# A change to a kernel

A Trainium2 kernel in raw Bass. Each change is traced through the code before it is run; then its result is given, and at the end why.

## The inputs

The reference program's inputs, by name, type and shape:

~~~text
x: float32 [16, 100, 512]
ctx_1024: float32 [16, 361, 256]
L0_xattn_Wq: float32 [512, 2048]
L0_xattn_Wk: float32 [256, 2048]
L0_xattn_Wv: float32 [256, 2048]
L0_xattn_Wo: float32 [2048, 512]
L0_xattn_gq: float32 [128]
L0_xattn_gk: float32 [128]
L0_ffn_w_gate: float32 [2048, 512]
L0_ffn_w_up: float32 [2048, 512]
L0_ffn_w_down: float32 [512, 2048]
~~~

## The kernel

This version passes the check below. Parts that the changes do not touch are left out, as marked.

~~~python
import concourse.bass as bass
from concourse import mybir
from contextlib import ExitStack
F32 = mybir.dt.float32
F32R = mybir.dt.float32r
BF16 = mybir.dt.bfloat16
FP8 = mybir.dt.float8e4
ALU = mybir.AluOpType
ACT = mybir.ActivationFunctionType
AX = mybir.AxisListType
P = 128
B, SQ, DIM = 16, 100, 512
SK, CD = 361, 256
H, D = 16, 128
INNER = H * D
FF = 2048
T = B * SQ
# ... lines 18 to 20 left out
DC, CC, FC = DIM // P, CD // P, FF // P
HG = 4
NG = H // HG
KW = [121, 120, 120]
KO = [0, 121, 241]
QS = 4
GB = 4
GT = GB * SQ
G = B // GB
LAST_B = B - 1
MAGIC = 1.5 * 2.0 ** 23
WC = 4
HB, HC = 256, 2
NB = FF // DIM
# ... lines 35 to 41 stand in the diff
    o_dram = nc.dram_tensor("o_dram", [H, D, T], F32, kind="Internal").ap()
    wt_dram = nc.dram_tensor("wt_dram", [3 * WC, P, FF // 2], BF16, kind="Internal").ap()
    with ExitStack() as top:
        def sbt(ctx, name, shape, dt=F32):
            return ctx.enter_context(nc.sbuf_tensor(name, shape, dt))
        def sem(name):
            return top.enter_context(nc.semaphore(name))
        d_q = [sem(f"d1_q{i}") for i in range(QS)]
        d_o = [sem(f"d2_o{i}") for i in range(2)]
# ... lines 51 to 53 left out
        ident = sbt(top, "ident", [P, P])
# ... lines 55 to 58 left out
        o_in = sbt(top, "o_in", [P, H, TT])
        wk_hi = sbt(top, "wk_hi", [P, CC, INNER], F32R)
        wk_lo = sbt(top, "wk_lo", [P, CC, INNER], F32R)
        wo_first = [w[:].rearrange("p c n -> p (c n)").rearrange("p (h n) -> p h n", n=DIM) for w in (wk_hi, wk_lo)]
        with ExitStack() as ctx:
# ... lines 64 to 74 left out
            queries(nc, sbt, sem, passed, weights, ident, rq_all, neg_half, asums, d_q, x, wq, wk, wv, gq, gk, w_ff,
                    ctxT, ctx_k, ident_in, q_dram)
            attention(nc, sbt, sem, passed, weights, ident, rq_all, neg_half, asums, w127, d_q, d_o, d_first, ctxT, ctx_k, w_ff,
                      q_dram, rk_dram, o_dram, o_in, wt_dram, wo, d_wo, wo_first)
        feed_forward(nc, sbt, sem, passed, ident, neg_half, w127, o_in, d_o, d_first, x, wo, d_wo, wo_first, had_in, o_dram,
# ... lines 80 to 84 left out
def apart(eng, passed):
    eng.sem_inc(passed, 1)
# ... lines 87 to 89 left out
def queries(nc, sbt, sem, passed, weights, ident, rq_all, neg_half, asums, d_q, x, wq, wk, wv, gq, gk, w_ff, ctxT,
# ... lines 91 to 95 left out
    with ExitStack() as ctx:
# ... lines 97 to 100 left out
        x_in = sb("x_in", [SQ, GB, DIM])
# ... lines 102 to 116 left out
        d_x = [s(f"d1_x{b}") for b in range(GB)]
# ... lines 118 to 139 left out
        sp_passed, pe_passed, dve_passed = (passed[e] for e in ("sp", "pe", "dve"))
# ... lines 141 to 145 left out
        def _(sp):
            xg = x.rearrange("(b q) n -> q b n", q=SQ)
            for b in range(GB):
                sp.dma_start(x_in[:, b, :], xg[:, b, :]).then_inc(d_x[b], 16)
            sp.dma_start(ident[:], ident_in).then_inc(d_id, 16)
# ... lines 151 to 156 left out
            def load_ff(g, c):
                src = w_ff[bass.ds(held(sp, g - 1), 1), c].rearrange("a p n -> p (a n)")
                sp.wait_ge(used[c % 2], held(sp, g * 2 + (1 + c // 2)))
                apart(sp, sp_passed)
                sp.dma_start(stage[:, c % 2, :], src).then_inc(d_st[c % 2], 16)
            for i in range(4):
                load_piece(i)
            def group(g, last):
                for h in range(H):
                    if h == 1 and not last:
                        nxt = held(sp, (g + 1) * GB)
                        sp.wait_ge(v_xn, nxt)
                        for b in range(GB):
                            sp.dma_start(x_in[:, b, :], xg[:, bass.ds(held(sp, nxt + b), 1), :].rearrange("q a n -> q (a n)")
                                         ).then_inc(d_x[b], 16)
                    dst = q_dram[bass.ds(held(sp, g * GB), GB), :, h, :].rearrange("b d q -> d b q")
                    sp.wait_ge(a_q, held(sp, g * H + h + 1))
                    sp.dma_start(dst, q_out[:, h % QS, :].rearrange("p (b q) -> p b q", q=SQ)).then_inc(d_q[h % QS], 16)
# ... lines 175 to 192 left out
        def _(pool):
# ... lines 194 to 204 left out
            def rms(g, part):
                pool.wait_ge(v_rq, g + 1)
                query_factors(nc, rq_all, neg_half, g, part).then_inc(g_rq, 1)
# ... lines 208 to 219 left out
        def _(pe):
            def busy(bank, w, m, count):
                for _ in range(count):
                    nc.tensor.matmul(bank[:, 0:m.shape[-1]], w, m, start=True, stop=True)
# ... lines 224 to 226 left out
            def transposes(g):
                if due(g * DC):
                    pe.wait_ge(v_xlo, g * DC)
# ... lines 230 to 251 left out
            def group(g, first, last_group):
                for h in range(H):
# ... lines 254 to 262 left out
                    for c in range(DC):
                        if h == 0:
                            pe.wait_ge(v_xlo, g * DC + c + 1)
# ... lines 266 to 290 left out
        def _(act):
# ... lines 292 to 294 left out
            def split(i):
                act.wait_ge(d_st[i % 2], 16 * (i // 2 + 1))
                nc.scalar.activation(pieces[i][1], staged(i), ACT.Copy).then_inc(a_whi, 1)
            def split_first(k):
                act.wait_ge(d_st[0], 16)
                nc.scalar.activation(pieces[0][1][:, :, halves[k]], staged(0)[:, :, halves[k]], ACT.Copy).then_inc((a_first, a_whi)[k], 1)
# ... lines 301 to 421 left out
def attention(nc, sbt, sem, passed, weights, ident, rq_all, neg_half, asums, w127, d_stored, d_o, d_first, ctxT, ctx_k, w_ff,
# ... lines 423 to 428 left out
    with ExitStack() as ctx:
# ... lines 430 to 475 left out
        def real(i, count):
            return not isinstance(i, int) or 0 <= i < count
# ... lines 478 to 498 left out
        def _(sp):
            def load_q(u, b, j):
                src = q_dram[bass.ds(held(sp, b), 1), :, j * HG:(j + 1) * HG, :].rearrange("a d h q -> d (a h) q")
# ... lines 502 to 504 left out
            def load_cT(b):
                b = held(sp, b)
                src = ctxT[bass.ds(b, 1)].rearrange("a (c p) k -> p (a c) k", p=P)
# ... lines 508 to 510 left out
            def load_cK(b):
                b = held(sp, b)
                src = [ctx_k[bass.ds(b, 1), KO[i]:KO[i] + KW[i], :].rearrange("a k c -> k (a c)") for i in range(3)]
# ... lines 514 to 530 left out
            def store_o(u, b, j):
                tok = held(sp, b * SQ)
                dst = o_dram[j * HG:(j + 1) * HG, :, bass.ds(tok, SQ)].rearrange("h d t -> d h t")
# ... lines 534 to 565 left out
            def store_w(k, piece, j):
                cols = slice(j * DIM // 2, (j + 1) * DIM // 2)
                dst = wt_dram[bass.ds(held(sp, piece), 1), :, cols].rearrange("a p n -> p (a n)")
# ... lines 569 to 604 left out
        def _(pe):
            def keys(m, j, h, slot):
# ... lines 607 to 609 left out
                for c in range(CC):
                    col = (j * HG + h) * D
# ... lines 612 to 658 left out
            def values(u, j):
# ... lines 660 to 662 left out
                for h in range(HG):
                    col = (j * HG + h) * D
# ... lines 665 to 697 left out
        def _(act):
            def high_cT(b, slot):
# ... lines 700 to 702 left out
                nc.scalar.activation(cT_hi[:, slot, :, 0:SK], cT_in[:], ACT.Copy).then_inc(a_cT, 1)
            def high_cK(b, slot):
# ... lines 705 to 708 left out
                for i in range(3):
                    nc.scalar.activation(cK_hi[0:KW[i], slot, i, :], cK_in[0:KW[i], i, :], ACT.Copy).then_inc(a_cK, 1)
            def high_q(u, count, j):
# ... lines 712 to 714 left out
                nc.scalar.activation(q_hi[:, j % 2, :], q_in[:, j % 2, :], ACT.Copy).then_inc(a_q, 1)
# ... lines 716 to 737 left out
            def high_pT(pair, u, j, half):
# ... lines 739 to 742 left out
                nc.scalar.activation(two_heads(pT_hi, j, half), psP[0:KW[0], :, 0:3 * SQ].rearrange("p k (i q) -> p k i q", q=SQ),
                                     ACT.Copy).then_inc(a_pT, 1)
            def copy_z(u, j):
# ... lines 746 to 748 left out
                nc.scalar.activation(z[:, j % 2, 0, :], psZ[0][:, 0:UQ], ACT.Copy).then_inc(a_z, 1)
            def copy_o(u, count, j):
                act.wait_ge(p_v, u + 1)
                if due(count):
                    act.wait_ge(d_o[j % 2], count)
                nc.scalar.activation(o[:, j % 2, :], psNV[:, 0:UQ], ACT.Copy).then_inc(a_o, 1)
            def load_w(k, piece, j):
                piece = piece if isinstance(piece, int) else act.snap(piece)
                src = w_ff.rearrange("w c p n -> (w c) p n")[bass.ds(piece, 1), :, j * DIM:(j + 1) * DIM]
# ... lines 758 to 761 left out
                act.dma_start(w_in[:, j % 2, :], src.rearrange("a p n -> p (a n)")).then_inc(d_w[j % 2], 16)
# ... lines 763 to 793 left out
        def _(dve):
            nc.vector.memset(psP[:], 0.0).then_inc(v_zero, 1)
            dve.wait_ge(p_sum, 1)
            nc.vector.tensor_scalar(wsc[:], psZ[0][:, 0:3], 1.0 / (DIM * FF), EPS, ALU.mult, ALU.max).then_inc(v_mean, 1)
            dve.wait_ge(v_mean, 1)
            for w in range(3):
                for i, factor in enumerate((0.5, -0.5)):
                    nc.vector.tensor_scalar(bounds[:, w * WC:(w + 1) * WC, i], wsc[:, w:w + 1].to_broadcast([P, WC]), factor,
                                            None, ALU.mult).then_inc(v_bounds, 1)
            nc.vector.tensor_scalar(w127[:], wsc[:], 1.0 / 127.0, None, ALU.mult).then_inc(v_bounds, 1)
# ... lines 804 to 808 left out
            def round_w(k, piece, j):
# ... lines 810 to 818 left out
                nc.vector.scalar_tensor_tensor(w_out[:, j % 2, :], w_in[:, j % 2, :], bound[:, 0:1], below[:], ALU.is_gt,
                                               ALU.subtract, saturate=False).then_inc(v_wt, 1)
            def low_cT(b, slot):
                dve.wait_ge(a_cT, b)
                nc.vector.tensor_tensor(cT_lo[:, slot, :, 0:SK], cT_in[:], cT_hi[:, slot, :, 0:SK].bitcast(F32),
                                        ALU.subtract).then_inc(v_cT, 1)
# ... lines 825 to 830 left out
            def low_q(u, b, j):
                dve.wait_ge(a_q, u + 1)
                nc.vector.tensor_tensor(q_lo[:, j % 2, :], q_in[:, j % 2, :], q_hi[:, j % 2, :].bitcast(F32),
                                        ALU.subtract).then_inc(v_q, 1)
                nc.vector.tensor_copy(rq[:, j % 2, :], rq_all[:, bass.ds(b, 1), j * HG:(j + 1) * HG]
                                      .rearrange("p a h -> p (a h)")).then_inc(v_rq, 1)
            def low_k(m, j, h):
                dve.wait_ge(a_k, m + 1)
                nc.vector.tensor_tensor(k_lo[:, j, h, :], psK[h % 2][:, 0:SKP], k_hi[:, j, h, :].bitcast(F32),
                                        ALU.subtract).then_inc(v_klo, 1)
            def mean_squares(u):
# ... lines 842 to 844 left out
                nc.vector.tensor_scalar(ms[:], psNV[:, 0:SK], 1.0 / D, EPS, ALU.mult, ALU.add).then_inc(v_ms, 1)
            def low_pT(pair, j, half):
                dve.wait_ge(a_pT, pair + 1)
                nc.vector.tensor_tensor(two_heads(pT_lo, j, half), psP[0:KW[0], :, 0:3 * SQ].rearrange("p k (i q) -> p k i q", q=SQ),
                                        two_heads(pT_hi, j, half).bitcast(F32), ALU.subtract).then_inc(v_pT, 1)
# ... lines 850 to 866 left out
            def negate_max(n, j, h):
                k = slice(h % 2, h % 2 + 1)
                dve.wait_ge(v_max, n + 1)
                nc.vector.tensor_scalar(nb[:, k], mx[:, k], rq[:, j % 2, h:h + 1], -1.0, ALU.mult,
                                        ALU.mult).then_inc(v_nb, 1)
# ... lines 872 to 906 left out
def feed_forward(nc, sbt, sem, passed, ident, neg_half, w127, o_in, d_stored, d_first, x, wo, d_wo, wo_first, had_in, o_dram,
                 wt_dram, out):
    HF = FF // 2
    with ExitStack() as ctx:
        sb = lambda name, shape, dt=F32: sbt(ctx, name, shape, dt)
        s = sem
        HALF = H // 2
        wo_hi, wo_lo = (sb(n, [P, HALF, DIM], F32R) for n in ("wo_hi", "wo_lo"))
        wt = sb("wt", [P, 3, WC, FF], FP8)
        stage = sb("stage3", [P, 2, FF])
        had = sb("had", [P, HC, HB], F32R)
        o_hi, o_lo = sb("o_hi", [P, H, TT], F32R), sb("o_lo", [P, H, TT], F32R)
        x_in, xn, xr = (sb(n, [P, DIM]) for n in ("x_in3", "xn3", "xr"))
        x1 = sb("x1", [P, 3, DIM])
        st, mv, ve, rstd = sb("st3", [P, 6]), sb("mv3", [P, 2]), sb("ve3", [P, 1]), sb("rstd3", [P, 1])
        xT_hi, xT_lo = sb("xT3_hi", [P, DC, TT], F32R), sb("xT3_lo", [P, DC, TT], F32R)
        mx4 = sb("mx4", [P, NB])
        mx, am, rc, sq = (sb(n, [P, 2]) for n in ("mx3", "am3", "rc3", "sq3"))
        al, ald = sb("al", [P, 2]), sb("ald", [P, 1])
        mag1, mag2 = sb("mag1", [P, DIM]), sb("mag2", [P, FF])
        q1, q1T = sb("q1", [P, DIM], BF16), sb("q1T", [P, DC, TT], BF16)
        q2, q2T = sb("q2", [P, FF], BF16), sb("q2T", [P, FC, TT], BF16)
        sil = sb("sil", [P, 2, DIM])
        hid = stage[:, 0, :].rearrange("p (n j) -> p n j", j=DIM)
        half_rot = stage[:, 1, :].rearrange("p (n j) -> p n j", j=DIM)
        hT_hi, hT_lo = sb("hT_hi", [P, FC, TT], F32R), sb("hT_lo", [P, FC, TT], F32R)
        y = sb("y", [P, DIM])
        ident_b = sb("ident_b", [P, P], BF16)
        warm = sb("warm3", [P, 1])
        psB = ctx.enter_context(nc.psum_tensor("psB", [P, NB, DIM], F32))
        psA = ctx.enter_context(nc.psum_tensor("psA", [P, DIM], F32))
        psF = ctx.enter_context(nc.psum_tensor("psF", [P, DIM], F32))
        psT = [ctx.enter_context(nc.psum_tensor(f"psT{i}", [P, DIM], F32)) for i in range(2)]
        psTb = [t[:].bitcast(BF16) for t in psT]
        d_o, d_x, d_out = s("d3_o"), s("d3_x"), s("d3_out")
        d_q2T = [s("d3_q2T0"), s("d3_q2T1")]
        a_w, v_w, d_had, v_had, d_wt, v_ident, g_zero = s("a3_w"), s("v3_w"), s("d3_had"), s("v3_had"), s("d3_wt"), s("v3_ident"), s("g3_zero")
        a_o, v_o, g_o = s("a3_o"), s("v3_o"), s("g3_o")
        p_out, p_xT, p_rx, p_q1T, p_gu, p_hT, p_rh, p_down = (
            s(f"p3_{n}") for n in ("out", "xT", "rx", "q1T", "gu", "hT", "rh", "down"))
        v_x1, v_st, v_ag, v_ve, g_rs, v_xn, v_xr = (s(n) for n in ("v3_x1", "v3_st", "v3_ag", "v3_ve", "g3_rs", "v3_xn", "v3_xr"))
        a_xT, v_xT = s("a3_xT"), s("v3_xT")
        v_mx4 = s("v3_mx4")
        v_scale = [s(f"v3_scale{i}") for i in range(2)]
# ... lines 951 to 956 stand in the diff
        slots = [place[:, k * HF:(k + 1) * HF] for place in (stage[:, 0, :], mag2) for k in range(2)]
        NO, OH = 4, H // 4
        AHEAD = 6
        sp_passed, pool_passed, pe_passed, dve_passed = (passed[e] for e in ("sp", "pool", "pe", "dve"))
        block = ctx.enter_context(nc.Block())
        def real(t):
            return not isinstance(t, int) or 0 <= t < TILES
        def last_tile(t):
            return isinstance(t, int) and t == TILES - 1
        def pipeline(eng, step, reach):
            step(-2)
            step(-1)
            for i in range(0, TILES - reach):
                step(i)
            for i in range(TILES - reach, TILES):
                step(i)
# ... lines 973 to 1004 stand in the diff
            sp.dma_start(stage[:, 1, 0:HC * HB].rearrange("p (c n) -> p c n", c=HC), had_in.rearrange("(c p) n -> p c n", p=P)
                         ).then_inc(d_had, 16)
            for i in range(2):
                sp.wait_ge(d_stored[i], 16 * B * NG // 2)
            load_o(1, TT)
            for w in range(3):
                sp.dma_start(wt[:, w, :, :].bitcast(BF16), wt_dram[w * WC:(w + 1) * WC].rearrange("c p n -> p c n")
                             ).then_inc(d_wt, 16)
            load_x(1, TT)
            load_o(2, 2 * TT)
            load_x(2, 2 * TT)
            load_o(3, 3 * TT)
# ... lines 1017 to 1024 left out
            for i in range(1, TILES - 5):
                step(i)
            for i in range(TILES - 5, TILES):
                step(i)
            sp.wait_ge(d_out, 16 * TILES)
        @block.gpsimd
        def _(pool):
            nc.gpsimd.memset(x1[:], 0.0).then_inc(g_zero, 1)
# ... lines 1033 to 1036 left out
            def low_o(t):
                pool.wait_ge(a_o, t + NO)
                pool.wait_ge(v_xr, 2 * t)
                nc.gpsimd.tensor_tensor(o_lo[:], o_in[:], o_hi[:].bitcast(F32), op=ALU.subtract).then_inc(g_o, 1)
            def move_residuals(t):
                if due(t + 1):
                    pool.wait_ge(g_y, t + 1)
                pool.wait_ge(v_x1, min(t + 3, TILES) if isinstance(t, int) else t + 3)
                apart(pool, pool_passed)
                nc.gpsimd.tensor_copy(x1[:, 0, :], x1[:, 1, :]).then_inc(g_old, 1)
                pool.wait_ge(g_old, (t + 2) * 2 + 1)
                apart(pool, pool_passed)
                nc.gpsimd.tensor_copy(x1[:, 1, :], x1[:, 2, :]).then_inc(g_old, 1)
            def rotate_pair0(t):
                pool.wait_ge(v_h, t * NB + 2)
                if due(t * NB):
                    pool.wait_ge(p_hT, t * NB)
                src, dst = (r[:, 0:2, :].rearrange("p n (k j) -> p n k j", j=HB) for r in (hid, half_rot))
                for k, op in enumerate((ALU.add, ALU.subtract)):
                    nc.gpsimd.tensor_tensor(dst[:, :, k, :], src[:, :, 0, :], src[:, :, 1, :], op=op).then_inc(g_pair0, 1)
                pool.wait_ge(g_pair0, t * NB + 2)
                for b, op in enumerate((ALU.add, ALU.subtract)):
                    nc.gpsimd.tensor_tensor(hid[:, b, :], half_rot[:, 0, :], half_rot[:, 1, :], op=op).then_inc(g_pair0, 1)
            def rotate_across(t):
                pool.wait_ge(v_pair1, t * 6 + 6)
                pool.wait_ge(g_pair0, t * NB + NB)
                nc.gpsimd.tensor_tensor(half_rot[:, 2:4, :], hid[:, 0:2, :], hid[:, 2:4, :], op=ALU.subtract).then_inc(g_r2, 1)
            def result(t):
                pool.wait_ge(a_y, t + 1)
# ... lines 1066 to 1072 stand in the diff
                    inverse_deviation(i + 2)
                if real(i + 3) and not (isinstance(i, int) and i == -2):
                    low_o(i + 3)
                if not last_tile(i):
                    if real(i):
                        result(i)
                    move_residuals(i)
            pipeline(pool, step, 3)
        @block.tensor
        def _(pe):
            def out_proj(t, heads):
                if heads[0] == 0:
                    if not (isinstance(t, int) and t == 0):
# ... lines 1086 to 1090 left out
                for h in heads:
                    if isinstance(t, int) and t == 0 and h % 2 == 0:
# ... lines 1093 to 1095 left out
                    hi, lo = (a[:, h, :] if h < HALF else b[:, h - HALF, :] for a, b in zip(wo_first, (wo_hi, wo_lo)))
                    for i, (w, m) in enumerate(((o_hi, hi), (o_hi, lo), (o_lo, hi))):
# ... lines 1098 to 1106 left out
            def rotate_in(t):
                pe.wait_ge(v_xT, t + 1)
                if due(t):
                    pe.wait_ge(a_mag[0], t)
# ... lines 1111 to 1114 left out
                for k in range(DIM // HB):
                    for c in range(HC):
                        for m in (xT_hi, xT_lo):
                            last = nc.tensor.matmul(psF[:, k * HB:(k + 1) * HB], m[:, k * HC + c, :], had[:, c, :],
                                                    start=(c == 0 and m is xT_hi), stop=(c == HC - 1 and m is xT_lo))
                last.then_inc(p_rx, 1)
            def q1_T(t):
                pe.wait_ge(v_q[0], t + 1)
                if due(t * NB):
                    pe.wait_ge(v_hT, t * NB)
                for c in range(DC):
                    last = nc.tensor.transpose(psTb[1][:, c * P:(c + 1) * P], q1[:, c * P:(c + 1) * P], ident_b[:])
                last.then_inc(p_q1T, 1)
            def gate_up(t, j):
                if j == 0:
                    pe.wait_ge(a_q1T, t + 1)
                    if isinstance(t, int) and t == 0:
                        pe.wait_ge(d_wt, 48)
                if j < 2 and due(2 * t - 1 + j):
                    pe.wait_ge(a_mag[1], 2 * t - 1 + j)
                if due(t * NB + j - 1):
                    pe.wait_ge(v_h, t * NB + j - 1)
                apart(pe, pe_passed)
                for k in range(2):
                    for c in range(DC):
# ... lines 1140 to 1145 stand in the diff
                if n < 2:
                    pe.wait_ge(a_q1T, t + 1)
                else:
                    pe.wait_ge(v_hT, t * NB + n - 1)
                for c in range(DC):
                    last = nc.tensor.transpose(psT[n % 2][:, c * P:(c + 1) * P], half_rot[:, n, c * P:(c + 1) * P], ident[:])
                last.then_inc(p_hT, 1)
# ... lines 1153 to 1159 stand in the diff
                            last = nc.tensor.matmul(psB[:, n, k * HB:(k + 1) * HB], m[:, n * DC + k * HC + c, :], had[:, c, :],
                                                    start=(c == 0 and m is hT_hi), stop=(c == HC - 1 and m is hT_lo))
                last.then_inc(p_rh, 1)
            def down(t, k, rotated):
                if k == 0:
                    pe.wait_ge(a_mag[0], rotated)
                pe.wait_ge(d_q2T[k], t * 16 + 16)
                apart(pe, pe_passed)
                for i in range(k * FC // 2, (k + 1) * FC // 2):
                    last = nc.tensor.matmul(psF[:], q2T[:, i, :], wt[:, 2, i // WC, (i % WC) * DIM:(i % WC + 1) * DIM],
                                            start=(i == 0), stop=(i == FC - 1))
                if k == 1:
                    last.then_inc(p_down, 1)
            def busy(bank, count):
# ... lines 1174 to 1196 stand in the diff
                    rotate_hidden(i + 1, 0)
                    hidden_T(i + 1, 2)
                    rotate_hidden(i + 1, 1)
                    hidden_T(i + 1, 3)
                if isinstance(i, int) and i == -2:
                    busy(psT[0], 27)
                if real(i + 2):
                    norm_T(i + 2)
                if isinstance(i, int) and i == -2:
                    busy(psT[0], 5)
                if real(i + 1):
                    rotate_hidden(i + 1, 2)
                    rotate_hidden(i + 1, 3)
# ... lines 1210 to 1213 left out
                if isinstance(i, int) and i == TILES - 3:
                    busy(psA, 11)
                if real(i + 2):
                    q1_T(i + 2)
                if real(i + 3):
                    out_proj(i + 3, range(4, AHEAD))
            busy(psT[0], 6)
            pe.wait_ge(v_ident, 1)
            out_proj(0, range(0, AHEAD))
            pipeline(pe, step, 3)
# ... lines 1224 to 1230 stand in the diff
            def high_hT(t, n):
                act.wait_ge(p_hT, t * NB + n + 1)
                if n == 0:
                    if due(t * NB):
# ... lines 1235 to 1240 stand in the diff
                    act.wait_ge(p_rx, t)
                nc.scalar.activation(xT_hi[:].rearrange("p c t -> p (c t)"), psA[:], ACT.Copy).then_inc(a_xT, 1)
            def round1(t):
                act.wait_ge(v_scale[0], 5 * t + 4)
                if due(t):
                    act.wait_ge(v_q[0], t)
                nc.scalar.activation(mag1[:], psF[:], ACT.Copy, bias=MAGIC, scale=sq[:, 0:1]).then_inc(a_mag[0], 1)
            def round2(t, k):
                if k == 0:
                    act.wait_ge(v_scale[1], 5 * t + 4)
                    act.wait_ge(v_q[1], 2 * t)
                nc.scalar.activation(mag2[:, k * HF:(k + 1) * HF],
                                     psB[:, k * NB // 2:(k + 1) * NB // 2, :].rearrange("p n j -> p (n j)"), ACT.Copy,
                                     bias=MAGIC, scale=sq[:, 1:2]).then_inc(a_mag[1], 1)
            def copy_q1T(t):
                act.wait_ge(p_q1T, t + 1)
                if due(t * NB):
                    act.wait_ge(p_gu, t * NB)
                nc.scalar.activation(q1T[:].rearrange("p c t -> p (c t)"), psTb[1][:, 0:DIM], ACT.Copy).then_inc(a_q1T, 1)
            def scale_down(t):
                act.wait_ge(p_down, t + 1)
                act.wait_ge(d_out, t * 16)
                act.wait_ge(v_scale[1], 5 * t + 5)
                nc.scalar.activation(y[:], psF[:], ACT.Copy, scale=ald[:]).then_inc(a_y, 1)
            def silus(t, blocks):
                act.wait_ge(v_scale[0], 5 * t + 5)
                for j in blocks:
                    act.wait_ge(p_gu, t * NB + j + 1)
                    if due(t * NB + j - 1):
                        act.wait_ge(v_h, t * NB + j - 1)
                    nc.scalar.activation(sil[:, j % 2, :], psB[:, 2 * (j % 2), :], ACT.Silu, scale=al[:, 0:1]
                                         ).then_inc(a_sil, 1)
# ... lines 1273 to 1278 stand in the diff
                if real(i + 1):
                    high_hT(i + 1, 0)
                    high_hT(i + 1, 1)
                if real(i + 3) and not (isinstance(i, int) and i == -2):
                    high_o(i + 3)
                if real(i) and not last_tile(i):
                    scale_down(i)
                if real(i + 1):
# ... lines 1287 to 1292 left out
                if real(i + 1):
                    round2(i + 1, 0)
                if real(i + 2):
                    copy_q1T(i + 2)
                if real(i + 1):
                    round2(i + 1, 1)
            def high_wo(i):
                act.wait_ge(d_wo[i], 48)
                nc.scalar.activation(wo_hi[:, 2 * i:2 * i + 2, :].rearrange("p h n -> p (h n)"), slots[i], ACT.Copy
                                     ).then_inc(a_w, 1)
            act.wait_ge(d_first, 16)
            for k in range(NO):
                heads = slice(k * OH, (k + 1) * OH)
                nc.scalar.activation(o_hi[:, heads, :], o_in[:, heads, :], ACT.Copy).then_inc(a_o, 1)
# ... lines 1307 to 1311 left out
        def _(dve):
            nc.vector.tensor_copy(ident_b[:], ident[:]).then_inc(v_ident, 1)
            for k in range(NO):
                heads = slice(k * OH, (k + 1) * OH)
                dve.wait_ge(a_o, k + 1)
                nc.vector.tensor_tensor(o_lo[:, heads, :], o_in[:, heads, :], o_hi[:, heads, :].bitcast(F32),
                                        ALU.subtract).then_inc(v_o, 1)
            for i in range(PIECES):
                dve.wait_ge(a_w, i + 1)
                heads = slice(2 * i, 2 * i + 2)
                nc.vector.tensor_tensor(wo_lo[:, heads, :].rearrange("p h n -> p (h n)"), slots[i],
                                        wo_hi[:, heads, :].rearrange("p h n -> p (h n)").bitcast(F32),
                                        ALU.subtract).then_inc(v_w, 1)
            dve.wait_ge(v_w, PIECES)
            dve.wait_ge(d_had, 16)
            nc.vector.tensor_copy(had[:].rearrange("p c n -> p (c n)"), stage[:, 1, 0:HC * HB]).then_inc(v_had, 1)
            def low_hT(t, n):
                dve.wait_ge(a_hT, t * NB + n + 1)
                nc.vector.tensor_tensor(hT_lo[:, n * DC:(n + 1) * DC, :].rearrange("p c t -> p (c t)"), psT[n % 2][:],
                                        hT_hi[:, n * DC:(n + 1) * DC, :].rearrange("p c t -> p (c t)").bitcast(F32),
# ... lines 1332 to 1338 stand in the diff
                if due(t):
                    dve.wait_ge(v_xn, t)
                nc.vector.tensor_tensor(x1[:, 2, :], psA[:], x_in[:], ALU.add).then_inc(v_x1, 1)
                dve.wait_ge(v_x1, t + 1)
                nc.vector.bn_stats(st[:], x1[:, 2, :]).then_inc(v_st, 1)
                dve.wait_ge(v_st, t + 1)
                apart(dve, dve_passed)
                nc.vector.bn_aggr(mv[:], st[:]).then_inc(v_ag, 1)
                dve.wait_ge(v_ag, t + 1)
                nc.vector.tensor_scalar(ve[:], mv[:, 1:2], EPS, None, ALU.add).then_inc(v_ve, 1)
            def norm(t):
# ... lines 1350 to 1352 left out
                nc.vector.tensor_scalar(xn[:], x1[:, 2, :], mv[:, 0:1], rstd[:], ALU.subtract, ALU.mult).then_inc(v_xn, 1)
            def rotate_halves(t):
# ... lines 1355 to 1357 left out
                for k, op in enumerate((ALU.add, ALU.subtract)):
                    nc.vector.tensor_tensor(xr[:, k * HB:(k + 1) * HB], xn[:, 0:HB], xn[:, HB:], op).then_inc(v_xr, 1)
            def low_xT(t):
                dve.wait_ge(a_xT, t + 1)
                nc.vector.tensor_tensor(xT_lo[:].rearrange("p c t -> p (c t)"), psA[:],
                                        xT_hi[:].rearrange("p c t -> p (c t)").bitcast(F32), ALU.subtract).then_inc(v_xT, 1)
            def scales(i, t, peaks, n, factor, weight):
                c = slice(i, i + 1)
                norm_n = float(n) ** -0.5
                if due(t * (i + 1)):
                    dve.wait_ge(a_mag[i], t * (i + 1))
                nc.vector.tensor_reduce(mx[:, c], peaks, axis=AX.X, op=ALU.max, apply_absolute_value=True).then_inc(v_scale[i], 1)
                dve.wait_ge(v_scale[i], 5 * t + 1)
                nc.vector.tensor_scalar(am[:, c], mx[:, c], norm_n, EPS, ALU.mult, ALU.max).then_inc(v_scale[i], 1)
# ... lines 1372 to 1374 left out
                nc.vector.tensor_scalar(sq[:, c], rc[:, c], 127.0 * norm_n, None, ALU.mult).then_inc(v_scale[i], 1)
                nc.vector.tensor_scalar(factor, weight, am[:, c], None, ALU.mult).then_inc(v_scale[i], 1)
            def peak(t, n):
                dve.wait_ge(p_rh, t * NB + n + 1)
                if due(5 * t - 4):
                    dve.wait_ge(v_scale[1], 5 * t - 4)
                nc.vector.tensor_reduce(mx4[:, n:n + 1], psB[:, n, :], axis=AX.X, op=ALU.max,
                                        apply_absolute_value=True).then_inc(v_mx4, 1)
            def scales1(t):
                dve.wait_ge(p_rx, t + 1)
                if due(t * NB):
                    dve.wait_ge(a_sil, t * NB)
                if due(t * NB):
                    dve.wait_ge(v_h, t * NB)
                scales(0, t, psF[:], DIM, al[:], w127[:, 0:2])
            def scales2(t):
                dve.wait_ge(v_mx4, t * NB + NB)
                dve.wait_ge(a_y, t)
                scales(1, t, mx4[:], FF, ald[:], w127[:, 2:3])
            def to_int(q, mag, count):
                nc.vector.tensor_scalar(q, mag, MAGIC, 127.0, ALU.subtract, ALU.min).then_inc(count, 1)
            def ints1(t):
                dve.wait_ge(a_mag[0], t + 1)
                if due(t):
# ... lines 1399 to 1405 stand in the diff
                    to_int(q2[:, k * HF:(k + 1) * HF], mag2[:, k * HF:(k + 1) * HF], v_q[1])
            def hidden(t, j):
                dve.wait_ge(a_sil, t * NB + j + 1)
                if j == 0:
                    if due(t):
                        dve.wait_ge(v_r2, t)
                    if due(t):
                        dve.wait_ge(g_r2, t)
                nc.vector.scalar_tensor_tensor(hid[:, j, :], psB[:, 2 * (j % 2) + 1, :], al[:, 1:2], sil[:, j % 2, :],
                                               ALU.mult, ALU.mult).then_inc(v_h, 1)
            def rotate_within(t, n):
                dve.wait_ge(v_h, t * NB + n + 1)
                if due(t * NB):
                    dve.wait_ge(p_hT, t * NB)
                for k, op in enumerate((ALU.add, ALU.subtract)):
                    nc.vector.tensor_tensor(half_rot[:, n, k * HB:(k + 1) * HB], hid[:, n, 0:HB], hid[:, n, HB:], op
                                            ).then_inc(v_pair1, 1)
            def rotate_pair1(t):
                dve.wait_ge(v_pair1, t * 6 + 4)
                for b, op in enumerate((ALU.add, ALU.subtract)):
                    nc.vector.tensor_tensor(hid[:, 2 + b, :], half_rot[:, 2, :], half_rot[:, 3, :], op).then_inc(v_pair1, 1)
            def rotate_across(t):
# ... lines 1428 to 1442 stand in the diff
                    rotate_within(i + 1, 2)
                    hidden(i + 1, 3)
                    rotate_within(i + 1, 3)
                    rotate_pair1(i + 1)
                    rotate_across(i + 1)
                if real(i + 2):
                    residual(i + 2)
                if isinstance(i, int) and i == -2:
                    dve.wait_ge(a_o, NO + 1)
                    nc.vector.tensor_tensor(o_lo[:], o_in[:], o_hi[:].bitcast(F32), ALU.subtract).then_inc(v_o, 1)
# ... lines 1453 to 1457 left out
                if real(i + 1):
                    low_hT(i + 1, 1)
                    peak(i + 1, 0)
                    low_hT(i + 1, 2)
                    peak(i + 1, 1)
# ... lines 1463 to 1477 left out
def kernel(x, ctx_1024, L0_xattn_Wq, L0_xattn_Wk, L0_xattn_Wv, L0_xattn_Wo, L0_xattn_gq, L0_xattn_gk,
# ... lines 1479 to 1485 left out
    down = np.asarray(L0_ffn_w_down).T.reshape(4, 4, P, DIM).transpose(0, 2, 1, 3).reshape(4, P, FF)
# ... lines 1487 to 1502 left out
~~~

## The check

Each version is built for the chip and then run in the instruction-level simulator with its race detector on. The run must end, and the outputs must be finite and agree with the reference within bounds. A version can fail by a data race, a semaphore race, a deadlock, NaN or inf, wrong values, a read of memory that it has not written, or a refusal by the build. The simulator fills memory that was never written with NaN and refuses most reads of bytes that still belong to an earlier tile.

## Change 1, to the kernel above

~~~diff
--- before.py
+++ after.py
@@ -35,7 +35,8 @@
 TT = P
 QW32 = P // HG
 TILES = -(-T // TT)
-LAST_TOK = T - TT
+TH = T - (TILES - 1) * TT
+assert 2 * TH == TT
 def build(nc, x, ctxT, ctx_k, wq, wk, wv, wo, gq, gk, w_ff, ident_in, had_in, out):
     q_dram = nc.dram_tensor("q_dram", [B, D, H, SQ], F32, kind="Internal").ap()
     rk_dram = nc.dram_tensor("rk_dram", [2, HG * SK], F32, kind="Internal").ap()
@@ -951,6 +952,7 @@
         a_mag, v_q = ([s(f"{n}{i}") for i in range(2)] for n in ("a3_mag", "v3_q"))
         a_q1T, a_sil, v_h, g_pair0, v_pair1, v_r2, g_r2 = (s(n) for n in ("a3_q1T", "a3_sil", "v3_h", "g3_pair0", "v3_pair1",
                                                                                   "v3_r2", "g3_r2"))
+        v_cross, a_half = s("v3_cross"), s("a3_half")
         a_hT, v_hT, a_y, g_y, v_y, g_old = s("a3_hT"), s("v3_hT"), s("a3_y"), s("g3_y"), s("v3_y"), s("g3_old")
         PIECES = HALF // 2
         wo_v = wo.rearrange("(j h d) n -> j d h n", d=D, h=2)
@@ -973,32 +975,41 @@
         @block.sync
         def _(sp):
             def load_o(t, tok):
-                src = o_dram[:, :, bass.ds(tok, TT)].rearrange("h d t -> d h t")
+                src = o_dram[:, :, bass.ds(tok, TH if last_tile(t) else TT)].rearrange("h d t -> d h t")
                 sp.wait_ge(v_o, NO + min(t, 2) - 1 if isinstance(t, int) else NO + 1)
                 if due(t - 2):
                     sp.wait_ge(g_o, t - 2)
-                sp.dma_start(o_in[:], src).then_inc(d_o, 16)
+                if last_tile(t):
+                    for k in range(2):
+                        sp.dma_start(o_in[:, :, k * TH:(k + 1) * TH], src).then_inc(d_o, 16)
+                else:
+                    sp.dma_start(o_in[:], src).then_inc(d_o, 16)
             def load_x(t, tok):
-                src = x[bass.ds(tok, TT), :]
+                src = x[bass.ds(tok, TH if last_tile(t) else TT), :]
                 sp.wait_ge(v_x1, t)
-                sp.dma_start(x_in[:], src).then_inc(d_x, 16)
+                if last_tile(t):
+                    for k in range(2):
+                        sp.dma_start(x_in[k * TH:(k + 1) * TH, :], src).then_inc(d_x, 16)
+                else:
+                    sp.dma_start(x_in[:], src).then_inc(d_x, 16)
             def start(t):
-                return min(t * TT, LAST_TOK) if isinstance(t, int) else t * TT
+                return t * TT
             def turn_q2(t):
                 if due(t):
                     sp.wait_ge(p_down, held(sp, t))
-                for k in range(2):
+                for k in range(1 if last_tile(t) else 2):
                     sp.wait_ge(v_q[1], held(sp, t * 2 + (k + 1)))
                     apart(sp, sp_passed)
                     sp.dma_start_transpose(q2T[:, k * FC // 2:(k + 1) * FC // 2, :],
                                            q2[:, k * HF:(k + 1) * HF]).then_inc(d_q2T[k], 16)
             def store(t, tok):
-                dst = out[bass.ds(tok, TT), :]
+                dst = out[bass.ds(tok, TH if last_tile(t) else TT), :]
                 if last_tile(t):
-                    sp.wait_ge(v_y, 1)
+                    sp.wait_ge(v_y, 2)
+                    sp.dma_start(dst, y[0:TH, :]).then_inc(d_out, 16)
                 else:
                     sp.wait_ge(g_y, t + 1 if isinstance(t, int) else sp.snap(t + 1))
-                sp.dma_start(dst, y[:]).then_inc(d_out, 16)
+                    sp.dma_start(dst, y[:]).then_inc(d_out, 16)
             for i in range(PIECES):
                 sp.dma_start(slots[i].rearrange("p (h n) -> p h n", h=2), wo_v[PIECES + i]).then_inc(d_wo[i], 16)
             sp.dma_start(x_in[:], x[0:TT, :]).then_inc(d_x, 16)
@@ -1066,7 +1077,7 @@
                 pool.wait_ge(g_old, (t + 2) * 2)
                 nc.gpsimd.tensor_tensor(y[:], y[:], x1[:, 0, :], op=ALU.add).then_inc(g_y, 1)
             def step(i):
-                if real(i + 1):
+                if real(i + 1) and not last_tile(i + 1):
                     rotate_pair0(i + 1)
                     rotate_across(i + 1)
                 if real(i + 2):
@@ -1140,6 +1151,36 @@
                         last = nc.tensor.matmul(psB[:, 2 * (j % 2) + k, :], q1T[:, c, :],
                                                 wt[:, k, c, j * DIM:(j + 1) * DIM], start=(c == 0), stop=(c == DC - 1))
                 last.then_inc(p_gu, 1)
+            def gate_up_halves(t, j):
+                if j == 0:
+                    pe.wait_ge(a_q1T, t + 1)
+                pe.wait_ge(a_mag[1], 2 * t - 1 + j)
+                pe.wait_ge(v_h, t * NB + j - 1)
+                apart(pe, pe_passed)
+                for k in range(2):
+                    for c in range(DC):
+                        for g in range(2):
+                            col = (j + g * NB // 2) * DIM
+                            last = nc.tensor.matmul(psB[g * TH:(g + 1) * TH, 2 * j + k, :], q1T[:, c, g * TH:(g + 1) * TH],
+                                                    wt[:, k, c, col:col + DIM], start=(c == 0), stop=(c == DC - 1),
+                                                    tile_position=(0, g * TH))
+                last.then_inc(p_gu, 1)
+            def hidden_T_halves(t, n):
+                pe.wait_ge(v_pair1, t * 6 + 5 + n)
+                pe.wait_ge(a_q1T, t + 1)
+                for c in range(DC):
+                    last = nc.tensor.transpose(psT[n][:, c * P:(c + 1) * P], hid[:, n, c * P:(c + 1) * P], ident[:])
+                last.then_inc(p_hT, 1)
+            def down_halves(t):
+                pe.wait_ge(a_mag[0], TILES)
+                pe.wait_ge(d_q2T[0], t * 16 + 16)
+                for i in range(FC // 2):
+                    for g in range(2):
+                        chunk = i + g * FC // 2
+                        last = nc.tensor.matmul(psF[g * TH:(g + 1) * TH, :], q2T[:, i, g * TH:(g + 1) * TH],
+                                                wt[:, 2, chunk // WC, (chunk % WC) * DIM:(chunk % WC + 1) * DIM],
+                                                start=(i == 0), stop=(i == FC // 2 - 1), tile_position=(0, g * TH))
+                last.then_inc(p_down, 1)
             def hidden_T(t, n):
                 if n % 2 == 0:
                     pe.wait_ge(g_r2 if n else v_r2, t + 1)
@@ -1153,7 +1194,7 @@
             def rotate_hidden(t, n):
                 pe.wait_ge(v_hT, t * NB + n + 1)
                 if n == 0:
-                    pe.wait_ge(v_h, t * NB + NB)
+                    pe.wait_ge(v_h, t * NB + (NB // 2 if last_tile(t) else NB))
                 for k in range(DIM // HB):
                     for c in range(HC):
                         for m in (hT_hi, hT_lo):
@@ -1174,23 +1215,31 @@
                 for _ in range(count):
                     nc.tensor.matmul(bank[:], wo_first[0][:, 0, 0:P], wo_first[0][:, 0, :], start=True, stop=True)
             def step(i):
+                if i == TILES - 2:
+                    for j in range(NB // 2):
+                        gate_up_halves(i + 1, j)
+                    busy(psA, 7)
+                    down(i, 0, TILES)
+                    hidden_T_halves(i + 1, 0)
+                    hidden_T_halves(i + 1, 1)
+                    down(i, 1, TILES)
+                    for n in range(NB // 2):
+                        rotate_hidden(i + 1, n)
+                    return
+                if last_tile(i):
+                    busy(psA, 27)
+                    down_halves(i)
+                    return
                 front = i + 2 if not isinstance(i, int) else min(i + 2, TILES)
                 for j in range(NB):
                     if real(i + 1):
                         gate_up(i + 1, j)
                 if real(i + 2):
                     out_proj(i + 2, range(AHEAD, H))
-                late = isinstance(i, int) and i == TILES - 2
-                if late:
-                    down(i, 0, front)
-                    down(i, 1, front)
-                    busy(psA, 13)
                 if real(i + 1):
                     hidden_T(i + 1, 0)
                     hidden_T(i + 1, 1)
-                if isinstance(i, int) and i == TILES - 1:
-                    busy(psA, 27)
-                if real(i) and not late:
+                if real(i):
                     down(i, 0, front)
                     down(i, 1, front)
                 if real(i + 1):
@@ -1224,7 +1273,7 @@
         @block.scalar
         def _(act):
             def high_o(t):
-                act.wait_ge(d_o, t * 16)
+                act.wait_ge(d_o, t * 16 + (16 if last_tile(t) else 0))
                 act.wait_ge(v_o, NO + min(t, 2) - 1 if isinstance(t, int) else NO + 1)
                 act.wait_ge(p_out, t)
                 nc.scalar.activation(o_hi[:], o_in[:], ACT.Copy).then_inc(a_o, 1)
@@ -1235,6 +1284,17 @@
                         act.wait_ge(p_rh, t * NB)
                 nc.scalar.activation(hT_hi[:, n * DC:(n + 1) * DC, :].rearrange("p c t -> p (c t)"),
                                      psT[n % 2][:], ACT.Copy).then_inc(a_hT, 1)
+            def copy_half(t, n):
+                act.wait_ge(p_hT, t * NB + n + 1)
+                nc.scalar.activation(half_rot[:, n, 0:DIM // 2].rearrange("p (c t) -> p c t", t=TH),
+                                     psT[n][:].rearrange("p (c g t) -> p c g t", g=2, t=TH)[:, :, 1, :], ACT.Copy
+                                     ).then_inc(a_half, 1)
+            def high_halves(t, n):
+                act.wait_ge(v_cross, 2 * n + 2)
+                if n == 0:
+                    act.wait_ge(p_rh, t * NB)
+                nc.scalar.activation(hT_hi[:, n * DC:(n + 1) * DC, :].rearrange("p c t -> p (c t)"), half_rot[:, 2 + n, :],
+                                     ACT.Copy).then_inc(a_hT, 1)
             def high_xT(t):
                 act.wait_ge(p_xT, t + 1)
                 if due(t):
@@ -1273,6 +1333,15 @@
             def step(i):
                 if isinstance(i, int) and i == -2:
                     high_o(1)
+                if i == TILES - 2:
+                    silus(i + 1, range(NB // 2))
+                    for n in range(NB // 2):
+                        copy_half(i + 1, n)
+                    for n in range(NB // 2):
+                        high_halves(i + 1, n)
+                    scale_down(i)
+                    round2(i + 1, 0)
+                    return
                 for j in range(NB):
                     if real(i + 1):
                         silus(i + 1, (j,))
@@ -1332,7 +1401,7 @@
                                         ALU.subtract).then_inc(v_hT, 1)
             def residual(t):
                 dve.wait_ge(p_out, t + 1)
-                dve.wait_ge(d_x, t * 16 + 16)
+                dve.wait_ge(d_x, t * 16 + (32 if last_tile(t) else 16))
                 dve.wait_ge(g_zero, 1)
                 if due(t * 2):
                     dve.wait_ge(g_old, t * 2)
@@ -1399,7 +1468,7 @@
                     dve.wait_ge(p_q1T, t)
                 to_int(q1[:], mag1[:], v_q[0])
             def ints2(t):
-                for k in range(2):
+                for k in range(1 if last_tile(t) else 2):
                     dve.wait_ge(a_mag[1], 2 * t + k + 1)
                     if due(t):
                         dve.wait_ge(d_q2T[k], t * 16)
@@ -1428,15 +1497,57 @@
                 dve.wait_ge(v_pair1, t * 6 + 6)
                 dve.wait_ge(g_pair0, t * NB + NB)
                 nc.vector.tensor_tensor(half_rot[:, 0:2, :], hid[:, 0:2, :], hid[:, 2:4, :], ALU.add).then_inc(v_r2, 1)
+            def pair_halves(t):
+                dve.wait_ge(v_pair1, t * 6 + 4)
+                for b, op in enumerate((ALU.add, ALU.subtract)):
+                    nc.vector.tensor_tensor(hid[:, b, :], half_rot[:, 0, :], half_rot[:, 1, :], op).then_inc(v_pair1, 1)
+            def cross_halves(t, n):
+                dve.wait_ge(a_half, n + 1)
+                src = psT[n][:].rearrange("p (c g t) -> p c g t", g=2, t=TH)
+                dst = half_rot[:, 2 + n, :].rearrange("p (c g t) -> p c g t", g=2, t=TH)
+                for g, op in enumerate((ALU.add, ALU.subtract)):
+                    nc.vector.tensor_tensor(dst[:, :, g, :], src[:, :, 0, :],
+                                            half_rot[:, n, 0:DIM // 2].rearrange("p (c t) -> p c t", t=TH), op).then_inc(v_cross, 1)
+            def low_halves(t, n):
+                dve.wait_ge(a_hT, t * NB + n + 1)
+                dve.wait_ge(v_cross, 2 * n + 2)
+                hi, lo = (a[:, n * DC:(n + 1) * DC, :].rearrange("p c t -> p (c t)") for a in (hT_hi, hT_lo))
+                nc.vector.tensor_tensor(lo, half_rot[:, 2 + n, :], hi.bitcast(F32), ALU.subtract).then_inc(v_hT, 1)
+            def exchange_peaks(t):
+                dve.wait_ge(v_mx4, t * NB + NB // 2)
+                for g in range(2):
+                    nc.vector.tensor_copy(mx4[g * TH:(g + 1) * TH, NB // 2:NB], mx4[(1 - g) * TH:(2 - g) * TH, 0:NB // 2]
+                                          ).then_inc(v_mx4, 1)
             def last_result(t):
                 dve.wait_ge(p_down, t + 1)
                 dve.wait_ge(d_out, t * 16)
                 dve.wait_ge(g_old, (t + 2) * 2)
                 dve.wait_ge(v_scale[1], 5 * t + 5)
-                nc.vector.scalar_tensor_tensor(y[:], psF[:], ald[:], x1[:, 0, :], ALU.mult, ALU.add).then_inc(v_y, 1)
+                for g, rest in ((1, x1[TH:TT, 0, :]), (0, y[0:TH, :])):
+                    if g == 0:
+                        dve.wait_ge(v_y, 1)
+                    part = slice(g * TH, (g + 1) * TH)
+                    nc.vector.scalar_tensor_tensor(y[0:TH, :], psF[part, :], ald[part, :], rest, ALU.mult, ALU.add
+                                                   ).then_inc(v_y, 1)
             def step(i):
                 if last_tile(i):
                     last_result(i)
+                if i == TILES - 2:
+                    hidden(i + 1, 0)
+                    rotate_within(i + 1, 0)
+                    hidden(i + 1, 1)
+                    rotate_within(i + 1, 1)
+                    pair_halves(i + 1)
+                    cross_halves(i + 1, 0)
+                    cross_halves(i + 1, 1)
+                    low_halves(i + 1, 0)
+                    low_halves(i + 1, 1)
+                    peak(i + 1, 0)
+                    peak(i + 1, 1)
+                    exchange_peaks(i + 1)
+                    scales2(i + 1)
+                    ints2(i + 1)
+                    return
                 if real(i + 1):
                     for n in range(3):
                         hidden(i + 1, n)
~~~

### Trace

1. The hunks, in diff order.
 - Constants: `LAST_TOK` goes; `TH = T - (TILES - 1) * TT` comes.
 - Semaphores: `v_cross` and `a_half` are added.
 - Sync queue: `load_o`, `load_x`, `start`, `turn_q2` and `store` change for the last tile (`o_in`, `x_in`, `q2T`, `y`; `d_o`, `d_x`, `d_q2T[0]`, `d_out`).
 - Pool `step`: no rotation for the last tile.
 - PE: `gate_up_halves` (`psB`), `hidden_T_halves` (`psT`), `down_halves` (`psF`); `rotate_hidden`'s `v_h` count; `step` for 11 and 12.
 - ACT: `high_o` count; `copy_half` (`half_rot`), `high_halves` (`hT_hi`); `step` for 11.
 - DVE: `residual` count, `ints2`, `pair_halves`, `cross_halves`, `low_halves`, `exchange_peaks`, `last_result`; `step` for 11.

2. Sizes. T = 1600, TILES = 13, TH = 1600 - 1536 = 64, so the assert holds. Tile 12 starts at 1536 and takes 64 rows, ending at 1600. Its tokens are loaded twice, on columns or partitions 0-63 and 64-127.

3. Do the load counts agree? `d_o` holds 11*16 = 176 after tile 11 (tile 0 uses `d_first`), then 208; `high_o(12)` waits 192 + 16 = 208. `d_x` holds 192 after tile 11, then 224; `residual(12)` waits 192 + 32 = 224. `load_o(12)` waits `g_o` >= 10, which is `low_o(2)` to `low_o(11)`, so no earlier wait is open on `d_o`. `load_x(12)` waits `v_x1` >= 12, past `residual(11)`. Closed.

4. Gate and up. `gate_up_halves(12, j)` writes banks 2j and 2j+1, partitions 0-63 with blocks 0, 1 and 64-127 with blocks 2, 3. Its waits are `a_mag[1]` >= 23, 24 and `v_h` >= 47, 48. `round2(11, 0)` read banks 0-1 and gives 23; `round2(11, 1)` read banks 2-3 and gives 24; `hidden(11, 3)` gives 48. Could one group's `start` destroy the other's sum in the same bank? The Trainium skill's PSUM page states that on trn2 the clear covers the bank times the quadrants written; quadrants 0-1 and 2-3 are disjoint. Output partition 64 matches `tile_position=(0, g * TH)`. `silus` waits `p_gu` 49 and 50, which are given.

5. Hidden and first rotations. `hidden(12, 0)` waits `v_r2` and `g_r2` >= 12, given by tile 11, so `hid` is free. `rotate_within(12, 0)` and `(12, 1)` raise `v_pair1` from 72 to 76. `pair_halves` waits 76, and its two instructions give 77 and 78:
 `nc.vector.tensor_tensor(hid[:, b, :], half_rot[:, 0, :], half_rot[:, 1, :], op)`.
 Both read the whole of `half_rot[:, 0, :]` and `half_rot[:, 1, :]`. The first writes `hid[:, 0, :]`, the second `hid[:, 1, :]`.

6. Transposes. `hidden_T_halves(12, n)` waits `pe.wait_ge(v_pair1, t * 6 + 5 + n)`, so n = 0 waits 77 and n = 1 waits 78. With 77 only the first pair instruction is known to be finished. The transpose reads `hid[:, 0, :]`, which is complete, so that read is sound. It writes `psT[0]`, whose tile 11 readers are behind the `v_hT` waits of `rotate_hidden(11, 3)`. `psT[1]` also carried q1's transpose, and `a_q1T` >= 13 covers it. `p_hT` then reaches 49.

7. Does anything touch `half_rot` after 77 but before 78 is known? ACT runs `copy_half(12, 0)`: it waits `act.wait_ge(p_hT, t * NB + n + 1)`, that is 49, and writes `half_rot[:, n, 0:DIM // 2]`, that is block 0, columns 0-255. The second instruction of `pair_halves` reads those same columns. The chain to the write is `v_pair1` 77, PE transposes, `p_hT` 49, ACT. The value 78 is not in it.

8. Could another wait supply the order? ACT's earlier waits in this step are `p_gu` 49, 50 and `v_h` 47, 48, all before `pair_halves`. PE's waits before the n = 0 transposes are those of `gate_up_halves`, `a_mag[0]` and `d_q2T` for `down(11, ...)`, `v_pair1` 77 and `a_q1T` 13. None depends on the second subtract. Completion of one DVE instruction says nothing about the next one's reads. The wait for 78 comes in `hidden_T_halves(12, 1)`, after the transposes that raise `p_hT` to 49. ACT's write and DVE's read of block 0 are therefore unordered. By time, four transposes may outlast a 512-element `tensor_tensor`, so the values may survive, but no semaphore guarantees it.

9. `copy_half(12, 1)` waits `p_hT` 50, which follows 78, so block 1 is safe. `cross_halves` waits `a_half` n + 1 and writes `half_rot[:, 2 + n, :]`, last read by tile 11's transposes, which are earlier on PE than `p_hT` 49. `high_halves` waits `v_cross` 2 and 4; `p_rh` >= 48 frees `hT_hi` and `hT_lo`. `low_halves` brings `v_hT` to 49 and 50.

10. The arithmetic. After the transpose the token axis is (g, t); the sum goes to g = 0, block n, and the difference to g = 1, block n + 2, as `rotate_across` did. `rotate_hidden(12, n)` waits `v_h` >= 50 and fills `psB[:, n]` for n = 0, 1. `down_halves` takes `chunk = i + g * FC // 2`, matching that layout.

11. Peaks and ints. Two peaks bring `v_mx4` to 50; `exchange_peaks` waits 50 and adds two, giving 52, the count in `scales2`. Its reads are columns 0-1 and its writes columns 2-3. `round2(12, 0)` gives `a_mag[1]` 25, `ints2` gives `v_q[1]` 25, and `turn_q2(12)` waits 25. `d_q2T[0]` reaches 208 as `down_halves` wants. `psF` is free because `scales2(12)` waited for `a_y` >= 12.

12. The end. `last_result` reads partitions 64-127 of `psF`, `ald` and `x1` and writes `y[0:64]`; its two SBUF operands share a quadrant and there is one PSUM tensor. The second instruction waits `v_y` >= 1; `store` waits 2. `g_old` reaches 14*2 = 28. `d_out` ends at 208. Pool's missing `g_r2` and `g_pair0` for tile 12 have no waiter in the printed lines.

13. Weighing. Counts, layout and operands hold, and no deadlock shows. One fault stands: ACT's `copy_half(12, 0)` overwrites `half_rot[:, 0, 0:256]` with only `v_pair1` 77 behind it, while the second `pair_halves` instruction reads it. The missing ordering exists on every schedule, so the race detector is expected to report a data race in step 11. The remaining doubt is whether the detector judges by ordering or only by actual overlap in time.

Verdict before the run: it fails with a data race (chance of passing: 17 in 100).

### Result

The version failed with a data race.

~~~text
RaceCondition: Single-core race (core 0)
WRITE(stage3) without proper synchronization with prior op READ(stage3) which is DVE instruction #2446, but this WRITE is only synchronized with DVE instructions through #2445.
Prior Instruction I-22954 : DVE TensorTensor out=[dt.float32@stage3_set+512:[[4096, 128], [1, 512]]] in=[dt.float32@stage3_set+2048:[[4096, 128], [1, 512]], dt.float32@stage3_set+2560:[[4096, 128], [1, 512]]] op=AluOpType.subtract  update:S[v3_pair1]++1
Current Instruction I-21705 : ACT Activation wait:S[p3_hT]>=49 out=[dt.float32@stage3_set+2048:[[4096, 128], [1, 256]]] in=[dt.float32@psT0_set+64:[[512, 128], [128, 4], [1, 64]], 0, 1, 0] func=ActivationFunctionType.Copy  update:S[a3_half]++1
~~~

## Trying a fix

Steps 7 and 8 found this: the unordered WRITE is `copy_half(12, 0)` behind `p3_hT` 49, and READ #2446 is the second `pair_halves` subtract; `v_pair1` 77 covers only #2445. The n = 0 transposes must also wait for 78, which orders both readers before ACT's write.

~~~diff
--- before.py
+++ after.py
@@ -1167,5 +1167,5 @@
                 last.then_inc(p_gu, 1)
             def hidden_T_halves(t, n):
-                pe.wait_ge(v_pair1, t * 6 + 5 + n)
+                pe.wait_ge(v_pair1, t * 6 + 6)
                 pe.wait_ge(a_q1T, t + 1)
                 for c in range(DC):
~~~

Now `p_hT` 49 follows `v_pair1` 78, so both `pair_halves` reads precede ACT's write of block 0. The count 78 is reached without anything from these transposes, so no deadlock arises, and n = 1 keeps its old threshold. No buffer or increment changes. The printed `v_cross` handoffs wait for both halves of a pair. The remaining risk is a second race or a value fault in the last tile that the first failure hid. Chance of passing: 85 in 100.

The patched version passed the check.

The pass confirms that order behind 78 removes the report, and the check found no second fault; it was not run on a chip. The patch cures the fault with more order than needed: the n = 0 transposes no longer may overlap the subtract. "The n = 0 transposes must also wait for 78" is too strong; `act.wait_ge(v_pair1, t * 6 + 6)` in `copy_half` would order the write too, though no run tested it.

## Why change 1 failed

The deciding rule comes from the message: a compute engine's write must be synchronized with every earlier read of those bytes by another engine, here up to DVE instruction #2446. The count comes from the code. A wait that is right for a consumer's own read of `hid[:, 0, :]` passes on no more order than it asked for. Before the change no printed ACT line wrote `half_rot`, so no such write depended on that chain.

On a chip nothing orders the pair either. Whether the subtract would always finish before four transposes and the ACT start is a matter of timing, not run, so harm is unclear.

The trace in hindsight. Steps 7 and 8 decided it, and the runs bear them out: the failing version was reported, and the patched version, in which only the threshold for n = 0 differs, passed.

Two steps have incomplete lists. Step 4 gives `a_mag[1]` and `v_h` as the waits of `gate_up_halves(12, j)`; for j = 0 it also waits `a_q1T` >= 13, which changes nothing there. Step 8 says "ACT's earlier waits in this step are `p_gu` 49, 50 and `v_h` 47, 48"; `silus` also waits `v_scale[0]` >= 65. That count comes from `scales1(12)`, before `pair_halves`, so the conclusion stands.

Step 8's "four transposes may outlast" a subtract is a guess that no run tests. The message speaks of missing synchronization, as the forecast in step 13 expected; neither run shows whether the two accesses overlapped in time. The recounted values 208, 224, 52, 25 and 28 hold.

To carry over. When a new write reuses a buffer that several instructions of one producer read, follow its wait chain back to the count of the last reader; a consumer that waits only for the first result passes on an order that stops short of the later reads.
